# A change to a kernel

A Trainium2 kernel in raw Bass. Each change is traced through the code before it is run; then its result is given, and at the end why.

## The inputs

From the reference program:

~~~python
kernel_name = 'mk_early_fusion_d2_tok_img1024_r4_b6b0b3'
~~~

The reference program's inputs, by name, type and shape:

~~~text
x: float32 [32, 3, 96, 96]
txt: float32 [32, 32, 256]
L0_tok_ln1_g: float32 [768]
L0_tok_ln1_b: float32 [768]
L0_tok_W_proj: float32 [768, 256]
L0_tok_b_proj: float32 [256]
L0_tok_ln2_g: float32 [256]
L0_tok_ln2_b: float32 [256]
L0_tok_cls_token: float32 [1, 1, 256]
L0_tok_pos_emb: float32 [1, 37, 256]
L0_attn_w_qkv: float32 [256, 768]
L0_attn_w_proj: float32 [256, 256]
L0_attn_b_proj: float32 [256]
L0_ffn_Wr: float32 [256, 8]
L0_ffn_W1: float32 [8, 256, 1024]
L0_ffn_W2: float32 [8, 1024, 256]
L1_attn_weight: float32 [4096, 256]
L1_ffn_clip_x: float32 [1]
L1_ffn_clip_down: float32 [1]
L1_ffn_w_gate: float32 [704, 256]
L1_ffn_w_up: float32 [704, 256]
L1_ffn_w_down: float32 [256, 704]
~~~

## The kernel

This version passes the check below. Parts that the changes do not touch are left out, as marked.

~~~python
from contextlib import ExitStack
import concourse.bass as bass
from concourse import mybir
F32 = mybir.dt.float32
F32R = mybir.dt.float32r
BF16 = mybir.dt.bfloat16
I32 = mybir.dt.int32
U32 = mybir.dt.uint32
ALU = mybir.AluOpType
ACT = mybir.ActivationFunctionType
X = mybir.AxisListType.X
EPS = 1e-5
NB = 32
NPT = 36
NT = 69
D = 256
NH = 16
HD = D // NH
HP = 32
PAIRS = NB // 2
SIDE = 6
PIX = 16
ROWS = 3 * PIX
NE = 8
CAP = NB * NT // NE
# ... lines 26 to 36 left out
        def _(sp):
            for s in used:
                sp.sem_clear(s)
def tokens(nc, k, ins):
    with ExitStack() as ctx:
        sb = lambda n, s, d=F32: ctx.enter_context(nc.sbuf_tensor(n, s, d))
        used = []
        sem = lambda n: used.append(ctx.enter_context(nc.semaphore(n))) or used[-1]
        img = [sb("img_hi", [128, ROWS, 96]), sb("img_lo", [64, ROWS, 96])]
        size = [128, 64]
        xn = [sb("xn_hi", [128, SIDE, ROWS * PIX]), sb("xn_lo", [64, SIDE, ROWS * PIX])]
# ... lines 48 to 56 left out
        st = [sb(f"tok_st{g}", [size[g], SIDE, 2, 6]) for g in range(2)]
        mv = [sb(f"tok_mv{g}", [size[g], SIDE, 2]) for g in range(2)]
        rs = [sb(f"tok_rs{g}", [size[g], SIDE]) for g in range(2)]
        xt = [sb(f"tok_xt{i}", [128, 6, 384]) for i in range(2)]
        zt = sb("tok_zt", [128, 2, NB, NPT])
        st2 = sb("tok_st2", [NPT, NB, 6])
        mv2 = sb("tok_mv2", [NPT, NB, 2])
# ... lines 64 to 66 left out
        s_w = sem("s_tok_w")
# ... lines 68 to 72 left out
        s_st = sem("s_tok_stats")
        s_mv = sem("s_tok_meanvar")
        s_ve = sem("s_tok_vareps")
        s_rs = sem("s_tok_rstd")
# ... lines 77 to 79 left out
        s_z = sem("s_tok_z")
        s_ze = sem("s_tok_z_evacuated")
        s_zt = sem("s_tok_z_tokens")
        s_st2 = sem("s_tok_stats2")
        s_mv2 = sem("s_tok_meanvar2")
        s_ve2 = sem("s_tok_vareps2")
        s_rs2 = sem("s_tok_rstd2")
        s_zn = sem("s_tok_zn")
        zero = sb("zero", [92, 6 * D])
        s_zero = sem("s_zero")
        bk = k.bank
        block = ctx.enter_context(nc.Block())
# ... lines 92 to 242 left out
    sb = lambda n, s, d=F32: ctx.enter_context(nc.sbuf_tensor(n, s, d))
# ... lines 244 to 272 left out
        sb = lambda n, s, d=F32: ctx.enter_context(nc.sbuf_tensor(n, s, d))
        used = []
        sem = lambda n: used.append(ctx.enter_context(nc.semaphore(n))) or used[-1]
        two = lambda n, s, d=F32: [sb(f"{n}{i}", s, d) for i in range(2)]
        four = lambda n, s, d=F32: [sb(f"{n}{i}", s, d) for i in range(4)]
        H = k.H
        st = two("at_st", [NT, 2, 6])
        mv = two("at_mv", [NT, 2, 2])
        rs = two("at_rs", [NT, 2])
# ... lines 282 to 293 left out
        s_st, s_mv, s_ve, s_rs, s_hn = (sem(f"s_at_{n}") for n in ("stats", "meanvar", "vareps", "rstd", "hn"))
# ... lines 295 to 297 left out
        s_S, s_mx, s_sub, s_exp, s_sum, s_rc, s_nrm = (
            sem(f"s_at_{n}") for n in ("scores", "max", "sub", "exp", "sum", "recip", "norm"))
        s_T, s_te, s_PV, s_xa, s_xd, s_hb = (
            sem(f"s_at_{n}") for n in ("turned", "turned_sb", "pv", "out_by_act", "out_by_dve", "bias"))
# ... lines 302 to 305 left out
        LAST = PAIRS - 1
        HT, Q, K, V, PROJ, BACK = range(6)
# ... lines 308 to 343 left out
        block = ctx.enter_context(nc.Block())
# ... lines 345 to 383 left out
            def turn(i, q, u):
                n = unit(i, q, u)
                pe.wait_ge(s_nrm, n + 1)
                if not (isinstance(n, int) and n == 0):
                    pe.wait_ge(s_te, n)
                for h in range(8):
                    x = pe.transpose(tb[0:NT, h // 4, NT * (h % 4):NT * (h % 4) + NT],
                                     eb[u][:, NT * h:NT * h + NT], k.ident[0:NT, 0:NT])
                x.then_inc(s_T, 1)
# ... lines 393 to 467 left out
            def turned(i, q, u):
                act.wait_ge(s_T, unit(i, q, u) + 1)
                copy(ets[u % 2][:].rearrange("p (c t) -> p c t", c=2), tb[0:NT, :, 0:CW]).then_inc(s_te, 1)
# ... lines 471 to 620 left out
def route(nc, k, ins):
    G = 4
    with ExitStack() as ctx:
        sb = lambda n, s, d=F32: ctx.enter_context(nc.sbuf_tensor(n, s, d))
        used = []
        sem = lambda n: used.append(ctx.enter_context(nc.semaphore(n))) or used[-1]
        two = lambda n, s, d=F32: [sb(f"{n}{i}", s, d) for i in range(2)]
# ... lines 628 to 632 left out
        st = two("rt_st", [NT, G, 6])
        mv = two("rt_mv", [NT, G, 2])
        rs = two("rt_rs", [NT, G])
        xm = two("rt_x", [NT, G, D])
        xT = two("rt_xT", [128, 2, G * NT])
# ... lines 638 to 640 left out
        ix = sb("rt_expert", [NT, G])
# ... lines 642 to 648 left out
        sl = two("rt_slot", [NT, G], U32)
        se = sb("rt_sum", [NT, G])
        s_w, s_c, s_st, s_ve, s_rs, s_x = (sem(f"s_rt_{n}") for n in ("w", "const", "stats", "vareps", "rstd", "x"))
        s_T, s_xT, s_lg, s_ch, s_dl, s_e = (
            sem(f"s_rt_{n}") for n in ("turned", "xT", "logits", "step", "less", "exp"))
        s_oh, s_rk, s_sl = (sem(f"s_rt_{n}") for n in ("onehot", "rank", "slot"))
        s_sc = [sem(f"s_rt_scattered{i}") for i in range(2)]
# ... lines 656 to 665 stand in the diff
                sp.wait_ge(s_sc[q], 16 * G * GN // 2)
        @block.tensor
        def _(pe):
            def group(i, q):
                n = i * 2 + q
                pe.wait_ge(s_x, n + 1)
                if not (isinstance(i, int) and i == 0 and q == 0):
                    pe.wait_ge(s_xT, n)
# ... lines 674 to 679 left out
                for j in range(G):
                    for c in range(2):
                        x = pe.matmul(bk[2 + q][0:NT, NE * j:NE * j + NE], xT[q][:, c, NT * j:NT * j + NT],
# ... lines 683 to 685 left out
                o = bk[4 + q][0:NT, 0:G * NE]
                pe.matmul(o, tri[:], oh[q][:].rearrange("p g e -> p (g e)"), start=True, stop=False)
                pe.matmul(o, ones[:], seen[q][:].rearrange("p g e -> p (g e)"), start=False,
                          stop=True).then_inc(s_rk, 1)
# ... lines 690 to 698 stand in the diff
                n = i * 2 + q
                act.wait_ge(s_T, n + 1)
                act.activation(xT[q][:], k.ps[:, 0:2, 0:G * NT], ACT.Copy).then_inc(s_xT, 1)
                act.wait_ge(s_dl, n + 1)
# ... lines 703 to 711 stand in the diff
                pool.wait_ge(s_ve, i * 2 + (q + 1))
                pool.tensor_tensor(rs[q][:], rs[q][:], k.mhalf[0:NT, 0:G], ALU.pow).then_inc(s_rs, 1)
            def scatter(i, q):
                pool.wait_ge(s_sl, i * 2 + (q + 1))
                pool.sem_inc(k.s_hold, 1)
                for j in range(G):
# ... lines 718 to 723 stand in the diff
            pool.wait_ge(s_c, 2)
# ... lines 725 to 743 left out
        def _(dve):
# ... lines 745 to 765 left out
                def step(x):
                    n[0] += 1
                    x.then_inc(s_ch, 1)
                    dve.wait_ge(s_ch, i * (2 * STEPS) + (q * STEPS + n[0]))
# ... lines 770 to 824 left out
            ln_stats(0, 1)
# ... lines 826 to 831 stand in the diff
    clear(nc, used)
def expert_weights(sp, k, ins, e, q):
    pick = lambda n: ins[n][bass.ds(e, 1), :, :].rearrange("a r c -> (a r) c")
    sp.dma_start(k.w1[q][:], pick("L0_ffn_W1").rearrange("(c p) f -> p c f", p=128)).then_inc(k.s_w1[q], 16)
    sp.dma_start(k.w2[q][:], pick("L0_ffn_W2").rearrange("(f p) d -> p f d", p=128)).then_inc(k.s_w2[q], 16)
def experts(nc, k, ins):
    R, J = 92, 3
    NF = FF // 128
    with ExitStack() as ctx:
        sb = lambda n, s, d=F32: ctx.enter_context(nc.sbuf_tensor(n, s, d))
        sem = lambda n: ctx.enter_context(nc.semaphore(n))
        two = lambda n, s, d=F32: [sb(f"{n}{i}", s, d) for i in range(2)]
        xe = two("ex_x", [R, J, D])
        xT = two("ex_xT", [128, 2, CAP])
# ... lines 846 to 852 left out
        s_T, s_xT, s_h, s_y, s_yT, s_B, s_ye = (
            sem(f"s_ex_{n}") for n in ("turned", "xT", "hidden", "y", "yT", "back", "y_sb"))
        s_hs = [sem("s_ex_h_by_act"), sem("s_ex_h_by_dve")]
        s_out = [sem(f"s_ex_out{i}") for i in range(2)]
        bk = k.bank
        LAST = NE // 2 - 1
# ... lines 859 to 861 left out
        block = ctx.enter_context(nc.Block())
        @block.gpsimd
        def _(pool):
            tied_weights(nc, k, ins, pool, wst, s_win, s_whi, s_wlo)
        @block.sync
        def _(sp):
            def load(i, q):
                if not (isinstance(i, int) and i == 0):
                    sp.wait_ge(s_T, i * 2 + (q - 1))
                sp.dma_start(xe[q][:], pick(xd, i * 2 + q)).then_inc(s_xe[q], 16)
            def weights(i, q):
# ... lines 873 to 890 left out
            def turn(i, q):
                n = i * 2 + q
                pe.wait_ge(s_xe[q], i * 16 + 16)
                if not (isinstance(i, int) and i == 0 and q == 0):
                    pe.wait_ge(s_xT, n)
                for c in range(2):
                    for j in range(J):
                        x = pe.transpose(bk[c][:, R * j:R * j + R], xe[q][:, j, 128 * c:128 * c + 128],
                                         k.ident[0:R, 0:R])
                x.then_inc(s_T, 1)
# ... lines 901 to 947 left out
        def _(act):
            def expert(i, q):
                n = i * 2 + q
                for f in range(0, NF, 2):
                    act.wait_ge(s_h, n * NF + f + 1)
                    act.activation(hid[q][:, f, :], bk[2][:, 0:CAP], ACT.Relu).then_inc(s_hs[0], 1)
                act.wait_ge(s_y, n + 1)
                act.activation(yT[q][:], k.ps[:, 4:6, 0:CAP], ACT.Copy).then_inc(s_yT, 1)
            with act.Fori(0, NE // 2) as i:
                expert(i, 0)
                expert(i, 1)
# ... lines 959 to 983 left out
def tied_weights(nc, k, ins, pool, wst, s_in, s_hi, s_lo):
    w = ins["L1_attn_weight"].rearrange("(h c p) e -> p h c e", c=2, p=128)
    def load(g):
        pool.dma_start(wst[g % 2][:], w[:, 4 * g:4 * g + 4]).then_inc(s_in[g % 2], 16)
    load(0)
    load(1)
    for g in range(4):
        flat = lambda t: t.rearrange("p h c e -> p (h c e)")
        hi, lo, src = flat(k.wlh[:, 4 * g:4 * g + 4]), flat(k.wll[:, 4 * g:4 * g + 4]), flat(wst[g % 2][:])
# ... lines 993 to 1000 left out
def tied_attention(nc, k, ins):
    with ExitStack() as ctx:
        sb = lambda n, s, d=F32: ctx.enter_context(nc.sbuf_tensor(n, s, d))
        used = []
        sem = lambda n: used.append(ctx.enter_context(nc.semaphore(n))) or used[-1]
        two = lambda n, s, d=F32: [sb(f"{n}{i}", s, d) for i in range(2)]
# ... lines 1007 to 1009 left out
        st = sb("ta_st", [NT, 2, 6])
        mv = sb("ta_mv", [NT, 2, 2])
        rs = sb("ta_rs", [NT, 2])
        xn = two("ta_x", [NT, 2, D])
# ... lines 1014 to 1025 left out
        s_z, s_sl, s_row, s_st, s_mv, s_ve, s_rs, s_xn = (
            sem(f"s_ta_{n}") for n in ("zeroed", "slot", "row_added", "stats", "mv", "vareps", "rstd", "x"))
        s_yg = [sem(f"s_ta_rows{p}") for p in range(2)]
        s_xh, s_xl, s_F, s_yT = (sem(f"s_ta_{n}") for n in ("xhi", "xlo", "front", "yT"))
        s_yd, s_S, s_exp, s_sum, s_rc, s_nrm, s_T, s_ah, s_al = (
            sem(f"s_ta_{n}") for n in ("ydiag", "scores", "exp", "sum", "recip", "norm", "turned", "at_hi", "at_lo"))
        s_av, s_oh, s_ol = (sem(f"s_ta_{n}") for n in ("av", "o_hi", "o_lo"))
        s_W0 = sem("s_ta_first_half_by_w")
# ... lines 1034 to 1039 stand in the diff
        wb = [k.bank[6], k.bank[7]]
        QUADS = NB // 4
        LAST = QUADS - 1
        zero = lambda n: isinstance(n, int) and n == 0
        def later(Q, u, d):
            if u + d < 8:
                return Q, u + d
            if isinstance(Q, int) and Q == LAST:
# ... lines 1048 to 1056 left out
        block = ctx.enter_context(nc.Block())
# ... lines 1058 to 1086 left out
            def turn(Q, u):
                n = unit(Q, u)
                pe.wait_ge(s_nrm, n + 1)
                if not zero(n):
                    pe.wait_ge(s_al, n)
                for h in range(8):
                    x = pe.transpose(tb[0:NT, h // 4, NT * (h % 4):NT * (h % 4) + NT],
                                     eb[u % 4][:, NT * h:NT * h + NT], k.ident[0:NT, 0:NT])
                x.then_inc(s_T, 1)
# ... lines 1096 to 1185 left out
            def turned(Q, u):
                act.wait_ge(s_T, unit(Q, u) + 1)
                copy(ah[u % 2][:].rearrange("p (c t) -> p c t", c=2), tb[0:NT, :, 0:CW]).then_inc(s_ah, 1)
# ... lines 1189 to 1223 left out
        def _(dve):
# ... lines 1225 to 1260 left out
            def turned(Q, u):
                dve.wait_ge(s_ah, unit(Q, u) + 1)
                r = lambda t: t.rearrange("p (c t) -> p c t", c=2)
                dve.tensor_tensor(r(al[u % 2][:]), tb[0:NT, :, 0:CW], r(ah[u % 2][:]),
                                  ALU.subtract).then_inc(s_al, 1)
            def values(Q, u, c):
# ... lines 1267 to 1269 left out
                dve.tensor_tensor(r(ol), vb[:, :, 0:CW].rearrange("p j (h t) -> p j h t", h=4), r(oh),
                                  ALU.subtract).then_inc(s_ol, 1)
            def add(Q, p):
# ... lines 1273 to 1278 stand in the diff
                    n1 = later(Q, u, 1)
                    if not first and u in (2, 3):
                        add(Q - 1, u - 2)
# ... lines 1282 to 1285 left out
                        ln_apply(Q + 1, (u - 3) // 2)
                    if nxt and u in (1, 3):
# ... lines 1288 to 1302 stand in the diff
                if not zero(Q):
                    pool.wait_ge(s_row, Q * 2 + (p - 1))
                    pool.sem_inc(k.s_hold, 1)
                pool.tensor_copy(sl[p][:], k.slot[:, bass.ds(Q * 4 + 2 * p, 2)]).then_inc(s_sl, 1)
                pool.wait_ge(s_sl, Q * 2 + (p + 1))
                pool.sem_inc(k.s_hold, 1)
                for j in range(2):
                    pool.indirect_dma_start(out=yg[p][j][:], out_offset=None, in_=k.yd[:],
                                            in_offset=bass.IndirectOffsetOnAxis(sl[p][:, j:j + 1], 0),
                                            bounds_check=NE * CAP - 1, oob_is_err=False).then_inc(s_yg[p], 16)
# ... lines 1313 to 1318 stand in the diff
                pool.tensor_tensor(xl[:, v, :], xn[p][:], xh[:, v, :], ALU.subtract).then_inc(s_xl, 1)
            def diagonal(Q, u):
# ... lines 1321 to 1334 left out
            def quad(Q, first, nxt):
                for u in range(8):
# ... lines 1337 to 1343 left out
                    if not first and u == 0:
                        x_low(Q, 1)
                    if nxt and u in (0, 1):
# ... lines 1347 to 1352 stand in the diff
            pool.wait_ge(s_z, 4)
            rows(0, 0)
            rows(0, 1)
            rstd(0, 0)
            rstd(0, 1)
            for u in range(3):
                diagonal(0, u)
            x_low(0, 0)
# ... lines 1361 to 1372 stand in the diff
    GT = G * NT
# ... lines 1374 to 1396 stand in the diff
        ih = sb("ml_ih", [128, 1])
# ... lines 1398 to 1533 stand in the diff
            xq = [c2.enter_context(nc.sbuf_tensor(f"ml_xq{i}", [NT, G, D], F32)) for i in range(2)]
            xb = [c2.enter_context(nc.sbuf_tensor(f"ml_xb{i}", [NT, G, D], BF16)) for i in range(2)]
# ... lines 1536 to 1543 stand in the diff
                def _(pool):
# ... lines 1545 to 1550 stand in the diff
                def _(pe):
                    def group(i, q):
                        n = i * 2 + q
                        pe.wait_ge(s_xb, n + 1)
                        if not (isinstance(i, int) and i == 0 and q == 0):
                            pe.wait_ge(s_xT, n)
# ... lines 1557 to 1583 left out
                def _(act):
                    def whole(i, q):
                        n = i * 2 + q
                        act.wait_ge(s_q2, n + 1)
                        if not (isinstance(i, int) and i == 0):
                            act.wait_ge(s_T, n - 1)
                        act.activation(xb[q][:], xq[q][:], ACT.Identity, bias=magic[0:NT, 0:1]).then_inc(s_xb, 1)
                    def group(i, q, nxt):
# ... lines 1592 to 1598 left out
                        for m in range(MI):
# ... lines 1600 to 1604 left out
                            act.activation(gt[m % 2][0:p, :], bk[2 + m % 2][0:p, 0:GT], ACT.Silu,
                                           scale=sg[0:p, m:m + 1]).then_inc(s_gt, 1)
                            if m == 2 and nxt:
                                whole(*((i, 1) if q == 0 else (i + 1, 0)))
                    act.wait_ge(s_z, 3)
# ... lines 1610 to 1612 left out
                    with act.Fori(1, GN // 2 - 1) as i:
                        group(i, 0, True)
                        group(i, 1, True)
                    group(GN // 2 - 1, 0, True)
                    group(GN // 2 - 1, 1, False)
# ... lines 1618 to 1631 stand in the diff
                            scaled(*((i, 1) if q == 0 else (i + 1, 0)))
                        for m in range(MI):
                            r = n * MI + m
                            p = PART[m]
                            dve.wait_ge(s_up, r + 1)
                            dve.wait_ge(s_gt, r + 1)
                            h = hh[0:p, m, bass.ds(i * (2 * GT) + q * GT, GT)]
                            dve.scalar_tensor_tensor(h, bk[4 + m % 2][0:p, 0:GT], su[0:p, m:m + 1],
                                                     gt[m % 2][0:p, :], ALU.mult, ALU.mult).then_inc(s_h, 1)
                            dve.wait_ge(s_h, r + 1)
                            dve.tensor_reduce(hmx[0:p, bass.ds(r, 1)], h, X, ALU.max,
                                              apply_absolute_value=True).then_inc(s_mx, 1)
# ... lines 1644 to 1659 left out
        with ExitStack() as c2:
# ... lines 1661 to 1663 left out
            magic = c2.enter_context(nc.sbuf_tensor("ml_magic2", [128, 1], F32))
            s_z, s_q1, s_q2, s_hb, s_D, s_dn, s_res = (
                sem(f"s_md_{n}") for n in ("zero", "q1", "q2", "hb", "down", "scaled", "residual"))
# ... lines 1667 to 1669 left out
                def _(sp):
                    with sp.Fori(0, GN) as g:
                        sp.wait_ge(s_res, g + 1)
                        for a, b, c in ((0, NPT, 1), (NPT, NPT + 1, 0), (NPT + 1, NT, NPT + 1)):
                            sp.dma_start(out[bass.ds(g * G, G), c:c + b - a, :].rearrange("b s d -> s b d"),
                                         k.H[a:b, bass.ds(g * G, G), :]).then_inc(s_out, 16)
                    sp.wait_ge(s_out, 48 * GN)
                @block.gpsimd
                def _(pool):
                    pool.memset(magic[:], -ROUND).then_inc(s_z, 1)
                    with pool.Fori(0, GN // 2) as i:
                        for q in range(2):
                            pool.wait_ge(s_dn, i * (2 * G) + (q * G + G))
                            h = k.samples(i * (2 * G) + q * G, G)
                            pool.tensor_tensor(h, h, dn[q][:].rearrange("p j d -> p (j d)"), ALU.add).then_inc(s_res, 1)
# ... lines 1685 to 1695 left out
                    def group(i, q, nxt):
                        if nxt:
                            scaled(*((i, 1) if q == 0 else (i + 1, 0)))
                        if not (isinstance(i, int) and i == 0):
                            dve.wait_ge(s_res, i * 2 + (q - 1))
                        for j in range(G):
                            dve.wait_ge(s_D, i * (2 * G) + (q * G + j + 1))
                            dve.tensor_tensor(dn[q][:, j, :], bk[j % 4][0:NT, 0:D], srow[:], ALU.mult).then_inc(s_dn, 1)
# ... lines 1704 to 1712 left out
                def _(act):
                    act.wait_ge(s_z, 1)
                    def whole(i, q):
                        n = i * 2 + q
                        act.wait_ge(s_q2, n + 1)
                        if not (isinstance(i, int) and i == 0):
                            act.wait_ge(s_D, i * (2 * G) + (q * G - G))
                        act.activation(hb[q][:, :, :, 0:NT].rearrange("p m j t -> p (m j) t"),
                                       hq[q][:].rearrange("p m (j t) -> p (m j) t", j=G), ACT.Identity,
                                       bias=magic[:, 0:1]).then_inc(s_hb, 1)
                    whole(0, 0)
                    whole(0, 1)
                    with act.Fori(1, GN // 2) as i:
                        whole(i, 0)
                        whole(i, 1)
                @block.tensor
                def _(pe):
                    def group(i, q):
                        pe.wait_ge(s_hb, i * 2 + (q + 1))
                        for j in range(G):
                            if not (isinstance(i, int) and i == 0 and q == 0):
                                pe.wait_ge(s_dn, i * (2 * G) + (q * G + j - G + 1))
                            for m in range(MI):
                                p = PART[m]
                                x = pe.matmul(bk[j % 4][0:NT, 0:D], hb[q][0:p, m, j, 0:NT], wdT[0:p, m, :],
                                              start=(m == 0), stop=(m == MI - 1))
                            x.then_inc(s_D, 1)
                    group(0, 0)
                    group(0, 1)
                    with pe.Fori(1, GN // 2) as i:
                        group(i, 0)
                        group(i, 1)
def build(nc, ins, out, stages):
    with ExitStack() as ctx:
        sb = lambda n, s, d=F32: ctx.enter_context(nc.sbuf_tensor(n, s, d))
        sem = lambda n: ctx.enter_context(nc.semaphore(n))
        k = Shared()
        k.ps = ctx.enter_context(nc.psum_tensor("ps", [128, 8, 512], F32))
        k.bank = [k.ps[:, b, :] for b in range(8)]
        k.H = sb("H", [NT, NB, D])
        k.sample = lambda b: k.H[:, bass.ds(b, 1), :].rearrange("p a d -> p (a d)")
        k.samples = lambda b, n: k.H[:, bass.ds(b, n), :].rearrange("p a d -> p (a d)")
        k.ident = sb("ident", [128, 128])
        k.mhalf = sb("minus_half", [128, 8])
        k.mask = sb("head_mask", [128, 8])
        k.sem = sem
        k.s_go = sem("s_constants")
        k.s_hold = sem("s_waits_held")
        constants(nc, k, sem)
        k.slot = sb("slot", [NT, NB], U32)
        k.gate = sb("gate", [NT, NB])
# ... lines 1764 to 1769 stand in the diff
        if stages > 1:
            attention(nc, k, ins)
        attn.close()
        if stages > 2:
            with ExitStack() as tied:
                k.wlh = tied.enter_context(nc.sbuf_tensor("tied_w_hi", [128, NH, 2, D], F32R))
                k.wll = tied.enter_context(nc.sbuf_tensor("tied_w_lo", [128, NH, 2, D], F32R))
# ... lines 1777 to 1810 left out
        def _(sp):
            for a, b, c in ((0, NPT, 1), (NPT, NPT + 1, 0), (NPT + 1, NT, NPT + 1)):
                sp.dma_start(out[:, c:c + b - a, :].rearrange("b s d -> s b d"), k.H[a:b, :, :]).then_inc(s_out, 16)
            sp.wait_ge(k.s_xd0, k.xd0)
            sp.wait_ge(s_out, 48)
# ... lines 1816 to 1835 left out
~~~

## The check

Each version is built for the chip and then run in the instruction-level simulator with its race detector on. The run must end, and the outputs must be finite and agree with the reference within bounds. A version can fail by a data race, a semaphore race, a deadlock, NaN or inf, wrong values, a read of memory that it has not written, or a refusal by the build. The simulator fills memory that was never written with NaN and refuses most reads of bytes that still belong to an earlier tile.

## Change 1, to the kernel above

~~~diff
--- before.py
+++ after.py
@@ -656,10 +656,12 @@
         bk = k.bank
         GN = NB // G
         STEPS = 18
+        weights = MlpWeights(nc, k, ins, ctx, sem)
         block = ctx.enter_context(nc.Block())
         @block.sync
         def _(sp):
             sp.dma_start(wr[:], ins["L0_ffn_Wr"].rearrange("(c p) e -> p c e", p=128)).then_inc(s_w, 16)
+            weights.load(sp)
             for e in range(2):
                 expert_weights(sp, k, ins, e, e)
             for q in range(2):
@@ -690,9 +692,12 @@
             pe.wait_ge(s_w, 16)
             group(0, 0)
             group(0, 1)
-            with pe.Fori(1, GN // 2) as i:
+            with pe.Fori(1, GN // 2 - 1) as i:
                 group(i, 0)
                 group(i, 1)
+            weights.turn(pe)
+            group(GN // 2 - 1, 0)
+            group(GN // 2 - 1, 1)
         @block.scalar
         def _(act):
             def group(i, q):
@@ -703,9 +708,14 @@
                 act.activation(dl[q][:], dl[q][:], ACT.Exp).then_inc(s_e, 1)
             group(0, 0)
             group(0, 1)
-            with act.Fori(1, GN // 2) as i:
+            weights.whole(act)
+            with act.Fori(1, GN // 2 - 1) as i:
                 group(i, 0)
                 group(i, 1)
+            weights.turned(act)
+            group(GN // 2 - 1, 0)
+            group(GN // 2 - 1, 1)
+            weights.sigmoid(act)
         @block.gpsimd
         def _(pool):
             def rstd(i, q):
@@ -718,6 +728,7 @@
                     pool.indirect_dma_start(out=k.xd[:], out_offset=bass.IndirectOffsetOnAxis(sl[q][:, j:j + 1], 0),
                                             in_=xm[q][:, j, :], in_offset=None, bounds_check=NE * CAP - 1,
                                             oob_is_err=False).then_inc(s_sc[q], 16)
+            weights.pads(pool)
             pool.memset(ones[:], 1.0)
             pool.memset(tri[:], 1.0).then_inc(s_c, 1)
             pool.iota(lane_i[:], pattern=[[0, G], [1, NE]], base=0, channel_multiplier=0).then_inc(s_c, 1)
@@ -826,6 +837,7 @@
             ln_apply(0, 0)
             dve.wait_ge(s_c, 5)
             groups(0, True)
+            weights.scales(dve)
             with dve.Fori(1, GN // 2 - 1) as i:
                 groups(i, True)
             groups(GN // 2 - 1, False)
@@ -1034,6 +1046,10 @@
         s_Wg = sem("s_ta_group_by_w")
         s_wT = [sem(f"s_ta_wT{e}") for e in range(2)]
         s_B, s_add = sem("s_ta_back"), sem("s_ta_added")
+        st2 = sb("ta_st2", [NT, 2, 6])
+        y2 = sb("ta_y2", [NT, 2, D])
+        s_st2, s_mv2, s_ve2, s_rs2, s_y2, s_mx, s_z2 = (
+            sem(f"s_ta_next_{n}") for n in ("stats", "mv", "vareps", "rstd", "y", "max", "zeroed"))
         sc = k.ps[:, 0:2, :]
         tb = k.ps[:, 2:4, :]
         vb = k.ps[:, 4:6, :]
@@ -1273,6 +1289,33 @@
                 dve.wait_ge(s_B, Q * 2 + (p + 1))
                 h = k.samples(Q * 4 + 2 * p, 2)
                 dve.tensor_tensor(h, h, vb[0:NT, 0, :], ALU.add).then_inc(s_add, 1)
+            def next_stats(Q, p):
+                m = Q * 2 + (p + 1)
+                dve.wait_ge(s_add, m)
+                dve.sem_inc(k.s_hold, 1)
+                for j in range(2):
+                    x = dve.bn_stats(st2[:, j, :], k.sample(Q * 4 + (2 * p + j)))
+                x.then_inc(s_st2, 1)
+                dve.wait_ge(s_st2, m)
+                dve.sem_inc(k.s_hold, 1)
+                for j in range(2):
+                    b = Q * 4 + (2 * p + j)
+                    x = dve.bn_aggr(k.mv[:, bass.ds(b, 1), :].rearrange("p a s -> p (a s)"), st2[:, j, :])
+                x.then_inc(s_mv2, 1)
+                dve.wait_ge(s_mv2, m)
+                dve.tensor_scalar(k.rs[:, bass.ds(Q * 4 + 2 * p, 2)], k.mv[:, bass.ds(Q * 4 + 2 * p, 2), 1],
+                                  EPS, None, ALU.add).then_inc(s_ve2, 1)
+            def next_max(Q, p):
+                m = Q * 2 + (p + 1)
+                dve.wait_ge(s_rs2, m)
+                for j in range(2):
+                    b = Q * 4 + (2 * p + j)
+                    x = dve.tensor_scalar(y2[:, j, :], k.sample(b), k.mv[:, bass.ds(b, 1), 0],
+                                          k.rs[:, bass.ds(b, 1)], ALU.subtract, ALU.mult)
+                x.then_inc(s_y2, 1)
+                dve.wait_ge(s_y2, m)
+                dve.tensor_reduce(k.amx[0:NT, bass.ds(Q * 4 + 2 * p, 2)], y2[:], X, ALU.max,
+                                  apply_absolute_value=True).then_inc(s_mx, 1)
             def quad(Q, first, nxt):
                 for u in range(8):
                     turned(Q, u)
@@ -1288,15 +1331,24 @@
                         add_rows(Q + 1, (u - 1) // 2)
                     if nxt and u in (2, 4):
                         ln_stats(Q + 1, (u - 2) // 2)
+                    if not first and u in (4, 6):
+                        next_stats(Q - 1, (u - 4) // 2)
+                    if not first and u in (5, 7):
+                        next_max(Q - 1, (u - 5) // 2)
                     values(Q, u, 1)
+            dve.memset(k.amx[:], 0.0).then_inc(s_z2, 1)
+            dve.wait_ge(s_z2, 1)
             for p in range(2):
                 add_rows(0, p)
                 ln_stats(0, p)
                 ln_apply(0, p)
             sums(0, 0)
             all_quads(dve, quad)
-            add(LAST, 0)
-            add(LAST, 1)
+            for p in range(2):
+                add(LAST, p)
+                next_stats(LAST, p)
+            for p in range(2):
+                next_max(LAST, p)
         @block.gpsimd
         def _(pool):
             def rows(Q, p):
@@ -1313,6 +1365,10 @@
             def rstd(Q, p):
                 pool.wait_ge(s_ve, Q * 2 + (p + 1))
                 pool.tensor_tensor(rs[:], rs[:], k.mhalf[0:NT, 0:2], ALU.pow).then_inc(s_rs, 1)
+            def next_rstd(Q, p):
+                pool.wait_ge(s_ve2, Q * 2 + (p + 1))
+                v = k.rs[:, bass.ds(Q * 4 + 2 * p, 2)]
+                pool.tensor_tensor(v, v, k.mhalf[0:NT, 0:2], ALU.pow).then_inc(s_rs2, 1)
             def x_low(Q, p):
                 pool.wait_ge(s_xh, Q * 2 + (p + 1))
                 v = slice(2 * p, 2 * p + 2)
@@ -1347,6 +1403,8 @@
                         rows(Q + 1, u)
                     if nxt and u in (2, 4):
                         rstd(Q + 1, (u - 2) // 2)
+                    if not first and u in (4, 6):
+                        next_rstd(Q - 1, (u - 4) // 2)
             for p in range(2):
                 for j in range(2):
                     pool.memset(yg[p][j][:], 0.0).then_inc(s_z, 1)
@@ -1361,12 +1419,125 @@
             x_low(0, 1)
             norm(0, 0)
             all_quads(pool, quad)
+            next_rstd(LAST, 0)
+            next_rstd(LAST, 1)
     clear(nc, used)
 QMAX = 127.0
 ROUND = 1.5 * 2.0 ** 23
 FI = 704
 MI = (FI + 127) // 128
 PART = [min(128, FI - 128 * m) for m in range(MI)]
+def mlp_tables(nc, k, sb, sem):
+    k.identb = sb("ml_ident", [128, 128], BF16)
+    k.wgT = sb("ml_wgT", [128, 2, FI], BF16)
+    k.wuT = sb("ml_wuT", [128, 2, FI], BF16)
+    k.wdT = sb("ml_wdT", [128, MI, D], BF16)
+    k.sg = sb("ml_sg", [128, MI])
+    k.su = sb("ml_su", [128, MI])
+    k.srow = sb("ml_srow", [NT, D])
+    k.sig = sb("ml_sig", [128, 2])
+    k.mv = sb("ml_mv", [NT, NB, 2])
+    k.rs = sb("ml_rs", [NT, NB])
+    k.amx = sb("ml_amx", [128, NB])
+class MlpWeights:
+    def __init__(self, nc, k, ins, ctx, sem):
+        sb = lambda n, s, d=F32: ctx.enter_context(nc.sbuf_tensor(n, s, d))
+        self.k, self.ins = k, ins
+        self.wg, self.wu = sb("mw_g", [128, MI, D]), sb("mw_u", [128, MI, D])
+        self.wd = sb("mw_d", [128, 2, FI])
+        self.wgb, self.wub = sb("mw_gb", [128, MI, D], BF16), sb("mw_ub", [128, MI, D], BF16)
+        self.wdb = sb("mw_db", [128, 2, FI], BF16)
+        self.sd = sb("mw_sd", [128, 2])
+        self.inv = sb("mw_inv", [128, 2 * MI + 2])
+        self.clip = sb("mw_clip", [128, 2])
+        self.magic = sb("mw_magic", [128, 2])
+        (self.s_w, self.s_z, self.s_id, self.s_ch, self.s_inv, self.s_r, self.s_q, self.s_T, self.s_e,
+         self.s_clip) = (sem(f"s_mw_{n}") for n in ("loaded", "zero", "ident", "step", "inverse", "rounded",
+                                                    "whole", "turned", "sb", "clip"))
+    def load(self, sp):
+        sp.wait_ge(self.s_z, 2)
+        for w, n in ((self.wg, "w_gate"), (self.wu, "w_up")):
+            src = self.ins[f"L1_ffn_{n}"]
+            sp.dma_start(w[:, 0:MI - 1, :], src[0:128 * (MI - 1), :]
+                         .rearrange("(m p) d -> p m d", p=128)).then_inc(self.s_w, 16)
+            sp.dma_start(w[0:PART[-1], MI - 1, :], src[128 * (MI - 1):FI, :]).then_inc(self.s_w, 16)
+        sp.dma_start(self.wd[:], self.ins["L1_ffn_w_down"].rearrange("(c p) i -> p c i", p=128)).then_inc(self.s_w, 16)
+        for j, n in enumerate(("x", "down")):
+            sp.dma_start(self.clip[:, j:j + 1], self.ins[f"L1_ffn_clip_{n}"].rearrange("(a b) -> a b", a=1)
+                         .broadcast_to([128, 1])).then_inc(self.s_clip, 16)
+    def pads(self, pool):
+        pool.memset(self.wg[:, MI - 1, :], 1.0).then_inc(self.s_z, 1)
+        pool.memset(self.wu[:, MI - 1, :], 1.0).then_inc(self.s_z, 1)
+        pool.memset(self.magic[:, 0:1], ROUND).then_inc(self.s_z, 1)
+        pool.memset(self.magic[:, 1:2], -ROUND).then_inc(self.s_z, 1)
+        pool.tensor_copy(self.k.identb[:], self.k.ident[:]).then_inc(self.s_id, 1)
+    def scales(self, dve):
+        k = self.k
+        dve.wait_ge(self.s_w, 80)
+        for w, s in ((self.wg, k.sg), (self.wu, k.su), (self.wd, self.sd)):
+            x = dve.tensor_reduce(s[:], w[:], X, ALU.max, apply_absolute_value=True)
+        x.then_inc(self.s_ch, 1)
+        dve.wait_ge(self.s_ch, 1)
+        for s in (k.sg, k.su, self.sd):
+            x = dve.tensor_scalar(s[:], s[:], 1.0 / QMAX, None, ALU.mult)
+        x.then_inc(self.s_ch, 1)
+        dve.wait_ge(self.s_ch, 2)
+        dve.reciprocal(self.inv[:, 0:MI], k.sg[:])
+        dve.reciprocal(self.inv[:, MI:2 * MI], k.su[:])
+        dve.reciprocal(self.inv[:, 2 * MI:2 * MI + 2], self.sd[:]).then_inc(self.s_inv, 1)
+    def sigmoid(self, act):
+        act.wait_ge(self.s_clip, 32)
+        act.activation(self.k.sig[:], self.clip[:], ACT.Sigmoid)
+    def whole(self, act):
+        act.wait_ge(self.s_inv, 1)
+        act.wait_ge(self.s_z, 4)
+        for w, o, m in ((self.wg, 0, MI), (self.wu, MI, MI), (self.wd, 2 * MI, 2)):
+            for j in range(m):
+                x = act.activation(w[:, j, :], w[:, j, :], ACT.Identity, bias=self.magic[:, 0:1],
+                                   scale=self.inv[:, o + j:o + j + 1])
+            x.then_inc(self.s_r, 1)
+        act.wait_ge(self.s_r, 3)
+        for w, b in ((self.wg, self.wgb), (self.wu, self.wub), (self.wd, self.wdb)):
+            act.activation(b[:].rearrange("p m d -> p (m d)"), w[:].rearrange("p m d -> p (m d)"), ACT.Identity,
+                           bias=self.magic[:, 1:2]).then_inc(self.s_q, 1)
+    def turn(self, pe):
+        k, bkb = self.k, [b.bitcast(BF16) for b in self.k.bank]
+        pe.wait_ge(self.s_id, 1)
+        pe.wait_ge(self.s_q, 3)
+        for t, b in enumerate((self.wgb, self.wub)):
+            if t:
+                pe.wait_ge(self.s_e, t)
+            for c in range(2):
+                for m in range(MI):
+                    x = pe.transpose(bkb[6 + c][:, 128 * m:128 * m + PART[m]],
+                                     b[0:PART[m], m, 128 * c:128 * c + 128],
+                                     k.identb[0:PART[m], 0:PART[m]])
+            x.then_inc(self.s_T, 1)
+        pe.wait_ge(self.s_e, 2)
+        for m in range(MI):
+            for c in range(2):
+                o = D * (m % 4) + 128 * c
+                x = pe.transpose(bkb[6 + m // 4][0:PART[m], o:o + 128],
+                                 self.wdb[:, c, 128 * m:128 * m + PART[m]], k.identb[:])
+        x.then_inc(self.s_T, 1)
+        pe.wait_ge(self.s_e, 3)
+        for c in range(2):
+            x = pe.matmul(k.bank[6][0:NT, 128 * c:128 * c + 128], self.sd[:, c:c + 1].broadcast_to([128, NT]),
+                          k.ident[:], start=True, stop=True)
+        x.then_inc(self.s_T, 1)
+    def turned(self, act):
+        k, bkb = self.k, [b.bitcast(BF16) for b in self.k.bank]
+        for t, w in enumerate((k.wgT, k.wuT)):
+            act.wait_ge(self.s_T, t + 1)
+            for c in range(2):
+                x = act.activation(w[:, c, :], bkb[6 + c][:, 0:FI], ACT.Copy)
+            x.then_inc(self.s_e, 1)
+        act.wait_ge(self.s_T, 3)
+        act.activation(k.wdT[:, 0:4, :].rearrange("p m d -> p (m d)"), bkb[6][:, 0:4 * D], ACT.Copy)
+        act.activation(k.wdT[:, 4, :], bkb[7][:, 0:D], ACT.Copy)
+        act.activation(k.wdT[0:PART[-1], 5, :], bkb[7][0:PART[-1], D:2 * D], ACT.Copy).then_inc(self.s_e, 1)
+        act.wait_ge(self.s_T, 4)
+        act.activation(k.srow[:], k.bank[6][0:NT, 0:D], ACT.Copy)
 def mlp(nc, k, ins, out):
     G = 4
     GN = NB // G
@@ -1374,23 +1545,11 @@
     with ExitStack() as ctx:
         sb = lambda n, s, d=F32: ctx.enter_context(nc.sbuf_tensor(n, s, d))
         sem = lambda n: ctx.enter_context(nc.semaphore(n))
-        two = lambda n, s, d=F32: [sb(f"{n}{i}", s, d) for i in range(2)]
-        identb = sb("ml_ident", [128, 128], BF16)
-        wgT = sb("ml_wgT", [128, 2, FI], BF16)
-        wuT = sb("ml_wuT", [128, 2, FI], BF16)
-        wdT = sb("ml_wdT", [128, MI, D], BF16)
-        sg = sb("ml_sg", [128, MI])
-        su = sb("ml_su", [128, MI])
-        sd = sb("ml_sd", [128, 2])
-        srow = sb("ml_srow", [NT, D])
-        clip = sb("ml_clip", [128, 2])
-        sig = sb("ml_sig", [128, 2])
-        amx = sb("ml_amx", [128, NB])
+        identb, wgT, wuT, wdT, sg, su, srow, sig = k.identb, k.wgT, k.wuT, k.wdT, k.sg, k.su, k.srow, k.sig
         gmx = sb("ml_gmx", [128, 1])
         amax = sb("ml_amax", [128, 1])
         sx = sb("ml_sx", [128, 1])
         ix = sb("ml_ix", [128, 1])
-        xn = sb("ml_x", [NT, NB, D])
         hh = sb("ml_h", [128, MI, NB * NT])
         hmx = sb("ml_hmx", [128, GN * MI])
         sh = sb("ml_sh", [128, 1])
@@ -1398,136 +1557,21 @@
         bk = k.bank
         bkb = [b.bitcast(BF16) for b in bk]
         with ExitStack() as c2:
-            wg = c2.enter_context(nc.sbuf_tensor("ml_wg", [128, MI, D], F32))
-            wu = c2.enter_context(nc.sbuf_tensor("ml_wu", [128, MI, D], F32))
-            wd = c2.enter_context(nc.sbuf_tensor("ml_wd", [128, 2, FI], F32))
-            wgb = c2.enter_context(nc.sbuf_tensor("ml_wgb", [128, MI, D], BF16))
-            wub = c2.enter_context(nc.sbuf_tensor("ml_wub", [128, MI, D], BF16))
-            wdb = c2.enter_context(nc.sbuf_tensor("ml_wdb", [128, 2, FI], BF16))
-            inv = c2.enter_context(nc.sbuf_tensor("ml_inv", [128, 2 * MI + 2], F32))
-            s_w, s_z, s_id, s_ch, s_q, s_T, s_e, s_clip = (
-                sem(f"s_mw_{n}") for n in ("loaded", "zero", "ident", "step", "whole", "turned", "sb", "clip"))
-            with nc.Block() as block:
-                @block.sync
-                def _(sp):
-                    sp.wait_ge(s_z, 2)
-                    for w, n in ((wg, "w_gate"), (wu, "w_up")):
-                        src = ins[f"L1_ffn_{n}"]
-                        sp.dma_start(w[:, 0:MI - 1, :], src[0:128 * (MI - 1), :]
-                                     .rearrange("(m p) d -> p m d", p=128)).then_inc(s_w, 16)
-                        sp.dma_start(w[0:PART[-1], MI - 1, :], src[128 * (MI - 1):FI, :]).then_inc(s_w, 16)
-                    sp.dma_start(wd[:], ins["L1_ffn_w_down"].rearrange("(c p) i -> p c i", p=128)).then_inc(s_w, 16)
-                    for j, n in enumerate(("x", "down")):
-                        sp.dma_start(clip[:, j:j + 1], ins[f"L1_ffn_clip_{n}"].rearrange("(a b) -> a b", a=1)
-                                     .broadcast_to([128, 1])).then_inc(s_clip, 16)
-                @block.gpsimd
-                def _(pool):
-                    pool.memset(wg[:, MI - 1, :], 1.0).then_inc(s_z, 1)
-                    pool.memset(wu[:, MI - 1, :], 1.0).then_inc(s_z, 1)
-                    pool.tensor_copy(identb[:], k.ident[:]).then_inc(s_id, 1)
-                @block.vector
-                def _(dve):
-                    n = [0]
-                    def step(x):
-                        n[0] += 1
-                        x.then_inc(s_ch, 1)
-                        dve.wait_ge(s_ch, n[0])
-                    dve.wait_ge(s_w, 80)
-                    for w, s in ((wg, sg), (wu, su), (wd, sd)):
-                        x = dve.tensor_reduce(s[:], w[:], X, ALU.max, apply_absolute_value=True)
-                    step(x)
-                    for s in (sg, su, sd):
-                        x = dve.tensor_scalar(s[:], s[:], 1.0 / QMAX, None, ALU.mult)
-                    step(x)
-                    dve.reciprocal(inv[:, 0:MI], sg[:])
-                    dve.reciprocal(inv[:, MI:2 * MI], su[:])
-                    step(dve.reciprocal(inv[:, 2 * MI:2 * MI + 2], sd[:]))
-                    for w, o, m in ((wg, 0, MI), (wu, MI, MI), (wd, 2 * MI, 2)):
-                        for j in range(m):
-                            x = dve.tensor_scalar(w[:, j, :], w[:, j, :], inv[:, o + j:o + j + 1], ROUND,
-                                                  ALU.mult, ALU.add)
-                    step(x)
-                    for w, b in ((wg, wgb), (wu, wub), (wd, wdb)):
-                        dve.tensor_scalar(b[:].rearrange("p m d -> p (m d)"), w[:].rearrange("p m d -> p (m d)"),
-                                          ROUND, QMAX, ALU.subtract, ALU.min).then_inc(s_q, 1)
-                @block.tensor
-                def _(pe):
-                    pe.wait_ge(s_id, 1)
-                    pe.wait_ge(s_q, 3)
-                    for w, b, o in ((wg, wgb, 0), (wu, wub, 2)):
-                        for c in range(2):
-                            for m in range(MI):
-                                x = pe.transpose(bkb[o + c][:, 128 * m:128 * m + PART[m]],
-                                                 b[0:PART[m], m, 128 * c:128 * c + 128],
-                                                 identb[0:PART[m], 0:PART[m]])
-                        x.then_inc(s_T, 1)
-                    for m in range(MI):
-                        for c in range(2):
-                            o = D * (m % 4) + 128 * c
-                            x = pe.transpose(bkb[4 + m // 4][0:PART[m], o:o + 128],
-                                             wdb[:, c, 128 * m:128 * m + PART[m]], identb[:])
-                    x.then_inc(s_T, 1)
-                    for c in range(2):
-                        x = pe.matmul(bk[6][0:NT, 128 * c:128 * c + 128], sd[:, c:c + 1].broadcast_to([128, NT]),
-                                      k.ident[:], start=True, stop=True)
-                    x.then_inc(s_T, 1)
-                @block.scalar
-                def _(act):
-                    act.wait_ge(s_clip, 32)
-                    act.activation(sig[:], clip[:], ACT.Sigmoid)
-                    for t, (w, o) in enumerate(((wgT, 0), (wuT, 2))):
-                        act.wait_ge(s_T, t + 1)
-                        for c in range(2):
-                            act.activation(w[:, c, :], bkb[o + c][:, 0:FI], ACT.Copy)
-                    act.wait_ge(s_T, 3)
-                    act.activation(wdT[:, 0:4, :].rearrange("p m d -> p (m d)"), bkb[4][:, 0:4 * D], ACT.Copy)
-                    act.activation(wdT[:, 4, :], bkb[5][:, 0:D], ACT.Copy)
-                    act.activation(wdT[0:PART[-1], 5, :], bkb[5][0:PART[-1], D:2 * D], ACT.Copy)
-                    act.wait_ge(s_T, 4)
-                    act.activation(srow[:], bk[6][0:NT, 0:D], ACT.Copy)
-        with ExitStack() as c2:
-            st = c2.enter_context(nc.sbuf_tensor("ml_st", [NT, NB, 6], F32))
-            mv = c2.enter_context(nc.sbuf_tensor("ml_mv", [NT, NB, 2], F32))
-            rs = c2.enter_context(nc.sbuf_tensor("ml_rs", [NT, NB], F32))
-            s_z, s_st, s_mv, s_ve, s_rs, s_x, s_mx, s_g, s_gd = (
-                sem(f"s_ml_{n}") for n in
-                ("zero", "stats", "meanvar", "vareps", "rstd", "x", "max", "gmax", "scale"))
+            s_g, s_gd, s_i = (sem(f"s_ml_{n}") for n in ("gmax", "over_partitions", "inverse"))
             with nc.Block() as block:
                 @block.vector
                 def _(dve):
-                    with dve.Fori(0, NB) as b:
-                        dve.bn_stats(st[:, bass.ds(b, 1), :].rearrange("p a s -> p (a s)"), k.sample(b)).then_inc(s_st, 1)
-                    dve.wait_ge(s_st, NB)
-                    for b in range(NB):
-                        x = dve.bn_aggr(mv[:, b, :], st[:, b, :])
-                    x.then_inc(s_mv, 1)
-                    dve.wait_ge(s_mv, 1)
-                    dve.tensor_scalar(rs[:], mv[:, :, 1], EPS, None, ALU.add).then_inc(s_ve, 1)
-                    dve.memset(amx[:], 0.0).then_inc(s_z, 1)
-                    dve.wait_ge(s_z, 1)
-                    dve.wait_ge(s_rs, NB // 8)
-                    with dve.Fori(0, NB) as b:
-                        x1 = xn[:, bass.ds(b, 1), :].rearrange("p a d -> p (a d)")
-                        dve.tensor_scalar(x1, k.sample(b), mv[:, bass.ds(b, 1), 0], rs[:, bass.ds(b, 1)],
-                                          ALU.subtract, ALU.mult).then_inc(s_x, 1)
-                    with dve.Fori(0, GN) as g:
-                        dve.wait_ge(s_x, g * G + G)
-                        dve.tensor_reduce(amx[0:NT, bass.ds(g * G, G)], xn[:, bass.ds(g * G, G), :], X, ALU.max,
-                                          apply_absolute_value=True).then_inc(s_mx, 1)
-                    dve.wait_ge(s_mx, GN)
-                    dve.tensor_reduce(gmx[:], amx[:], X, ALU.max).then_inc(s_g, 1)
+                    dve.tensor_reduce(gmx[:], k.amx[:], X, ALU.max).then_inc(s_g, 1)
                     dve.wait_ge(s_gd, 1)
                     dve.scalar_tensor_tensor(sx[:], amax[:], 1.0 / QMAX, sig[:, 0:1], ALU.mult, ALU.mult).then_inc(s_g, 1)
                     dve.wait_ge(s_g, 2)
-                    dve.reciprocal(ix[:], sx[:])
+                    dve.reciprocal(ix[:], sx[:]).then_inc(s_i, 1)
                     dve.tensor_scalar(sg[:], sg[:], sx[:, 0:1], None, ALU.mult)
                     dve.tensor_scalar(su[:], su[:], sx[:, 0:1], None, ALU.mult)
+                    dve.wait_ge(s_i, 1)
+                    dve.tensor_scalar(k.rs[:], k.rs[:], ix[0:NT, 0:1], None, ALU.mult)
                 @block.gpsimd
                 def _(pool):
-                    pool.wait_ge(s_ve, 1)
-                    for j in range(NB // 8):
-                        v = rs[:, 8 * j:8 * j + 8]
-                        pool.tensor_tensor(v, v, k.mhalf[0:NT, :], ALU.pow).then_inc(s_rs, 1)
                     pool.wait_ge(s_g, 1)
                     pool.partition_all_reduce(amax[:], gmx[:], 128, bass.bass_isa.ReduceOp.max).then_inc(s_gd, 1)
         with ExitStack() as c2:
@@ -1536,8 +1580,8 @@
             xT = [c2.enter_context(nc.sbuf_tensor(f"ml_xT{i}", [128, 2, GT], BF16)) for i in range(2)]
             gt = [c2.enter_context(nc.sbuf_tensor(f"ml_gt{i}", [128, GT], F32)) for i in range(2)]
             magic = c2.enter_context(nc.sbuf_tensor("ml_magic", [128, 1], F32))
-            s_z, s_q1, s_q2, s_xb, s_T, s_xT, s_gate, s_up, s_gt, s_h, s_mx, s_g, s_gd = (
-                sem(f"s_mg_{n}") for n in ("zero", "q1", "q2", "xb", "turned", "xT", "gate", "up", "silu", "h", "max",
+            s_z, s_q0, s_q1, s_q2, s_xb, s_T, s_xT, s_gate, s_up, s_gt, s_h, s_mx, s_g, s_gd = (
+                sem(f"s_mg_{n}") for n in ("zero", "scaled", "clipped", "rounded", "xb", "turned", "xT", "gate", "up", "silu", "h", "max",
                                            "gmax", "scale"))
             with nc.Block() as block:
                 @block.gpsimd
@@ -1545,6 +1589,18 @@
                     pool.memset(hmx[:], 0.0).then_inc(s_z, 1)
                     pool.memset(hh[:, MI - 1, :], 0.0).then_inc(s_z, 1)
                     pool.memset(magic[:], -ROUND).then_inc(s_z, 1)
+                    def rounded(i, q):
+                        n = i * 2 + q
+                        v = xq[q][:].rearrange("p j d -> p (j d)")
+                        pool.wait_ge(s_q0, n + 1)
+                        pool.sem_inc(k.s_hold, 1)
+                        pool.tensor_scalar(v, v, QMAX, -QMAX - 1.0, ALU.min, ALU.max).then_inc(s_q1, 1)
+                        pool.wait_ge(s_q1, n + 1)
+                        pool.sem_inc(k.s_hold, 1)
+                        pool.tensor_scalar(v, v, ROUND, None, ALU.add).then_inc(s_q2, 1)
+                    with pool.Fori(0, GN // 2) as i:
+                        rounded(i, 0)
+                        rounded(i, 1)
                     pool.wait_ge(s_g, 1)
                     pool.partition_all_reduce(amax[:], gmx[:], 128, bass.bass_isa.ReduceOp.max).then_inc(s_gd, 1)
                 @block.tensor
@@ -1618,14 +1674,13 @@
                 @block.vector
                 def _(dve):
                     def scaled(i, q):
-                        n = i * 2 + q
                         if not (isinstance(i, int) and i == 0):
-                            dve.wait_ge(s_xb, n - 1)
-                        x4 = xn[:, bass.ds(i * (2 * G) + q * G, G), :].rearrange("p j d -> p (j d)")
-                        v = xq[q][:].rearrange("p j d -> p (j d)")
-                        dve.tensor_scalar(v, x4, ix[0:NT, 0:1], QMAX, ALU.mult, ALU.min).then_inc(s_q1, 1)
-                        dve.wait_ge(s_q1, n + 1)
-                        dve.tensor_scalar(v, v, -QMAX - 1.0, ROUND, ALU.max, ALU.add).then_inc(s_q2, 1)
+                            dve.wait_ge(s_xb, i * 2 + (q - 1))
+                        for j in range(G):
+                            b = i * (2 * G) + (q * G + j)
+                            x = dve.tensor_scalar(xq[q][:, j, :], k.sample(b), k.mv[:, bass.ds(b, 1), 0],
+                                                  k.rs[:, bass.ds(b, 1)], ALU.subtract, ALU.mult)
+                        x.then_inc(s_q0, 1)
                     def group(i, q, nxt):
                         n = i * 2 + q
                         if nxt:
@@ -1764,6 +1819,7 @@
         k.xd = nc.dram_tensor("expert_rows", (NE * CAP, D), F32).ap()
         k.yd = nc.dram_tensor("expert_outputs", (NE * CAP, D), F32).ap()
         k.s_xd0 = sem("s_table_zeroed")
+        mlp_tables(nc, k, sb, sem)
         attn = ExitStack()
         attention_tables(nc, k, attn)
         tokens(nc, k, ins)
~~~

### Trace

1. The diff, in order.
- route: builds `MlpWeights` (SBUF `mw_*`, semaphores `s_mw_*`). It adds `load` on sync, `turn` on PE before the last two groups, `whole`/`turned`/`sigmoid` on ACT, `pads` on Pool and `scales` on DVE. The PE and ACT loops shorten to `Fori(1, GN // 2 - 1)`.
- tied_attention: adds `st2`, `y2`, seven semaphores, `next_stats`/`next_max` on DVE, `next_rstd` on Pool, and a memset of `k.amx`.
- mlp_tables: long-lived `k.*` buffers, allocated in `build` before `attn`.
- mlp: drops the weight block and the norm block. A small scale block multiplies `k.rs` by `ix`. `scaled` now normalises from `k.H`, and Pool's `rounded` clips and rounds.

2. Loop counts. GN = 32/4 = 8, so GN // 2 = 4. PE and ACT run i = 0 unrolled, Fori i = 1..2, then i = 3 with an integer index. `group(3, q)` has n = 6, 7. The guard `isinstance(i, int) and i == 0` is false for 3, so its waits remain. Every i runs once.

3. Pads against load. `pads` memsets `wg[:, 5, :]` and `wu[:, 5, :]`, each +1 on `s_z`; sync waits for 2 before its DMAs. Could the magic memsets supply the 2 before the pads land? `s_z` receives four Pool increments. Pool completes in FIFO order as an instruction queue, and the removed block likewise waited for 2, but with only two increments. Now four increments feed a wait for 2. The first two counts in order are the pads if same-engine completions are ordered; the Trainium skill describes Pool's queue as strict FIFO. It also says individual Q7 cores run ahead, while completion joins all eight. The passing code counts similarly: `s_c` is incremented by several Pool instructions with `pool.wait_ge(s_c, 2)` midway and `dve.wait_ge(s_c, 5)` later, and mlp's `s_z` takes three. In-order increments by one engine meet the wait in only one way. The suspicion closes on the FIFO queue.

4. DMA semaphores. Five weight loads give 80, and `scales` waits for 80, the total. Two clip loads give 32, and `sigmoid` waits for 32. Partition 64..127 of chunk 5 keeps 1.0, so its maximum is 1 and the reciprocal is finite. `wd` covers [128, 2, 704] in full. The loads are posted ahead of `expert_weights`, and sync stalls only on Pool's first two memsets, which have no wait before them.

5. `scales` on DVE, placed after `groups(0, True)`. The three reductions raise `s_ch` by one, on the last only. `wait_ge(s_ch, 1)` then guards reads of all three outputs; in-order completion on DVE covers the earlier two. The removed block had the same form through `step(x)`. The multiplies give `s_ch` = 2, and the last reciprocal raises `s_inv` once. `MlpWeights.s_ch` is named `s_mw_step`, distinct from `s_rt_step`.

6. `whole` on ACT, after ACT's groups 0 and 1. It waits for `s_inv` >= 1, which DVE produces after `groups(0, True)`. Does that DVE call need ACT work beyond group 1? `groups(i, True)` may prefetch LN for i+1, which needs Pool's rstd. The exponentials it consumes belong to groups 0 and 1 at ACT, already issued. DVE's body is not shown, but the `s_e` producers for i = 0 precede `whole`. PE's Fori may wait on ACT's `s_xT`, resumed after `whole`. No cycle shows.
The operations: 6 + 6 + 2 activations give `s_r` = 3. `scale=self.inv[:, ...]` and bias are [128,1] fp32 operands. fma(w, inv, ROUND) rounds once, where DVE rounded the product first; the difference is rare ties. The second pass adds -ROUND into bf16. The dropped min(QMAX) matters only if |w|·inv rounds to 128, which needs 127.5; w·(1/s) is within a few ulp of 127, so it cannot happen. `s_q` = 3.

7. `turn` on PE. It sits after Fori groups 4, 5 and before 6, 7. Banks: for the gate and up transposes bank 6 holds c = 0 and bank 7 c = 1. Group uses `k.ps[:, 0:2]` for turns, `bk[2 + q]` for logits and `bk[4 + q]` for ranks, so 6 and 7 are free among the lines printed. For t = 0, `s_T` = 1; ACT copies both banks, `s_e` = 1; t = 1 waits for 1. Then `s_e` >= 2 guards the down transposes, `s_e` >= 3 guards the matmul into bank 6. Output o reaches 768 + 128 + 128 = 1024 bf16, exactly one 2 KiB bank. Chunk m = 5 writes bank 7 columns 256..511, read as `D:2 * D`. The gate copy reads 0:FI on all 128 partitions: the outputs have 128 partitions. The matmul reads `self.sd`, written by DVE before `s_inv`; PE waits `s_q` = 3, which follows ACT's wait on `s_inv`. `wdT[64:128, 5]` stays unwritten as before, used only with `0:p`.
`bkb[6 + c][:, ...]` against 1- and 2-byte transposes: pairs are even and aligned.

8. PE/ACT interlock. PE in `turn` waits on `s_q`, after ACT's group 1, then on `s_e` from `turned`, after ACT's groups 4 and 5. Those need PE groups 4 and 5 (issued before `turn`) and `s_dl` from DVE for n = 5. DVE's body for i = 2 could need PE group 6 only if it looked ahead on PE results before issuing step 5; the printed call `groups(i, True)` takes ACT and PE results of its own i, its prefetch being LN. In-order chains complete.

9. Semaphore clear. route ends `clear(nc, used)`, and `sem` appends, so the `s_mw` ones are cleared too. ACT's last `sigmoid` and `srow` copies have no increment, but the block's end orders them; the removed block likewise ended with uncounted `srow` writes read in a later block.

10. Tied attention, `next_stats(Q - 1, 0)` at u = 4. `add(Q - 1, 0)` runs at u = 2 and `add(Q - 1, 1)` at u = 3, both earlier. With Q = 1: m = 1 and `s_add` reaches 1 at that add, 2 at u = 3. `wait_ge(s_add, 1)` may already see 2, same engine, in order. `st2` is reused at u = 6: the preceding bn_aggr finished, since `s_mv2` was waited. Counts: `s_st2` +1 per call, 16 in total. `next_rstd(Q - 1, 0)` runs on Pool at u = 4 after `s_ve2` >= 1; DVE `next_max` at u = 5 waits `s_rs2` >= 1. `y2` reuse: the next `next_max` writes while the prior tensor_reduce might still read it. What orders that? At u = 7 the next call waits `s_rs2` >= m, not `s_mx`. Same-engine DVE write after read streams in order, and the DRAIN keeps a later op from starting before an earlier one empties.

11. Tail. `add(LAST, 0)`, `next_stats(LAST, 0)`, `add(LAST, 1)`, `next_stats(LAST, 1)`, then `next_max` twice. Pool's `next_rstd(LAST, 0/1)` waits `s_ve2` 15, 16. DVE does not need Pool before both stats are issued. `next_stats(LAST, 1)` overwrites `st2` after `s_mv2` = 15. No cycle. Pool at u = 4 waits for DVE's `s_ve2`, placed before DVE's `values(Q, u, 1)`; DVE at u = 4 needs Pool's earlier diagonals, all of which precede. The Pool call is last in its u body.

12. `k.amx` is zeroed on 128 partitions before use; rows 0:NT are then overwritten. `s_z2` waited. Its address is held outside `attn`, so no alias.

13. mlp. The scale block: Pool reads gmx after `s_g` = 1. `sx` = amax/127·sig, `ix` = 1/sx, `s_i` waited, then `k.rs` scaled. `scaled` computes (x − mean)·rs·ix. Pool `rounded` clips and adds ROUND: each step waits `s_q0`, `s_q1`, and ACT waits `s_q2`. Overwrite of `xq[q]` by DVE waits `s_xb` >= n − 1, reached after ACT read it. Pool's loop starts at i = 0 and runs n = 0..7, while DVE emits `s_q0` for each n once. The later `s_g` wait follows the loop, and DVE's `s_g` needs `s_mx` after all groups. The sign of zero and float32 ops are legal on Pool in SBUF.

14. Space. `mlp_tables` adds per partition: identb 256, wgT and wuT 2816 each, wdT 3072, srow 1024, mv 256, small ones under 500: about 10.5 KiB, now resident through tokens, attention, route, experts and tied attention. MlpWeights in route: wg, wu 6144 each, wd 5632, wgb, wub 3072 each, wdb 2816, about 26.4 KiB. `y2` adds 2 KiB. In the tied phase wlh and wll take 32 KiB each, H takes 32 KiB. The total cannot be formed from the printed lines. In mlp, `xn` (32 KiB) goes.

15. Weighing. Every wait is matched, and buffers are written before first read. The riskiest new access is PE's reuse of banks 6 and 7 in `turn`, closed by `pe.wait_ge(self.s_e, t)` and the waits for 2 and 3. Remaining risk lies in unformed SBUF space and in the y2 rewrite. The forecast is a pass.

Verdict before the run: it passes the check (chance of passing: 70 in 100).

### Result

The version failed with a data race.

~~~text
RaceCondition: Single-core race (core 0)
WRITE(ta_y2) without proper synchronization with prior op READ(ta_y2) which is DVE instruction #1706, but this WRITE is only synchronized with DVE instructions through #1705.
Prior Instruction I-6734 : DVE TensorReduce wait:S[s_ta_next_y]>=15 out=[dt.float32@ml_amx_set+28:[[32, 69], [1, 2]]] in=[dt.float32@ta_y2_set:[[512, 69], [256, 2], [1, 256]]] op=AluOpType.max axis=AxisListType.X apply_absolute_value=True  update:S[s_ta_next_max]++1
Current Instruction I-6736 : DVE TensorScalarPtr wait:S[s_ta_next_rstd]>=16 out=[dt.float32@ta_y2_set:[[512, 69], [1, 256]]] in=[dt.float32@H_set+7680:[[8192, 69], [1, 256]], dt.float32@ml_mv_set+60:[[64, 69], [2, 1]], dt.float32@ml_rs_set+30:[[32, 69], [1, 1]]] op0=AluOpType.subtract reverse0=False op1=AluOpType.mult reverse1=False apply_transpose=False is_tensor_scalar_addr=False is_scalar_tensor_tensor=False is_tensor_tensor_scan=False negate_second_output=False 
~~~

## Trying a fix

Step 10 met this fault but excused it by DRAIN. The reduction (DVE #1706, `s_y2` >= 15) reads `y2` in `next_max(LAST, 0)`; the write waiting for `s_rs2` >= 16 opens `next_max(LAST, 1)`. Nothing waits on `s_mx`, so a wait there must finish every call.

~~~diff
--- before.py
+++ after.py
@@ -1317,4 +1317,5 @@
                 dve.tensor_reduce(k.amx[0:NT, bass.ds(Q * 4 + 2 * p, 2)], y2[:], X, ALU.max,
                                   apply_absolute_value=True).then_inc(s_mx, 1)
+                dve.wait_ge(s_mx, m)
             def quad(Q, first, nxt):
                 for u in range(8):
~~~

Call m raises `s_mx` to m, so the added wait is always met by the reduction just issued and the next `y2` write follows its read, in the loop and in the tail. It cannot deadlock and takes no memory. `st2` already has its wait on `s_mv2`. The remaining risk is mlp, which runs after the failing point: Pool's `rounded` and the scaled `k.rs` may hide a second fault, though their counts match. Chance of passing: 86 in 100.

The patched version passed the check.

The run confirms that a wait on `s_mx` after the reduction removes the race and that the check finds no second fault in mlp; the patched version was not run on a chip. "must finish every call" is false: only the two tail calls lacked an order. The patch over-orders: inside `quad` it holds `values(Q, u, 1)` behind the reduction. One wait between the tail calls is the narrower place.

## Why change 1 failed

The deciding rule is the message's: issue order on DVE does not order a write after an earlier read without a wait. Pool raises `s_rs2` after statistics that DVE issued before the reduction, so that count proves nothing about it. Before the change there was no `y2` to reuse.

Harm on a chip is unclear. The Trainium skill's VectorE page reports stale data for a read after a write with no wait, and this pair is a write after a read.

The trace in hindsight. Step 10 asked the right question of `y2`: "What orders that?" It closed it with "the DRAIN keeps a later op from starting before an earlier one empties". That is true only of an op that is held, and this write is not: all its operands start in partition 0, as those of the reduction do. The VectorE page calls the gap "not a data-visibility fence" and adds that an op that is not held starts earlier.

Step 10 tested only the u = 7 call, where a real chain exists. `turned` at u = 6 follows the u = 5 reduction and raises `s_al`. The PE's `turn` waits `pe.wait_ge(s_al, n)`, ACT then raises `s_ah`, and DVE's u = 7 `turned` waits for it. The wait that the patched version adds is therefore redundant in the loop. The printed lines hold a shorter order as well: `next_stats` runs between every other pair of consecutive `next_max` calls, and its wait on `s_st2` is met only by a DVE instruction issued after the earlier reduction.

Step 11 reached the tail, "then `next_max` twice", but checked only deadlock and `st2`. No such chain stands between those calls. Listing the waits there between the reduction and the next write to `y2` would have shown `s_rs2` alone. Step 15 named "the y2 rewrite" as remaining risk yet forecast a pass.

To carry over. When a helper that reuses a single buffer is called more than once, check at each call site which wait proves the previous reader finished. A completion semaphore that is raised but never waited on is a hint to look for a gap, since another wait may supply the order; VectorE issue order alone does not supply it for the race detector.
